# A change to a kernel

A Trainium2 kernel in raw Bass. Each change is traced through the code before it is run; then its result is given, and at the end why.

## The inputs

The reference program's inputs, by name, type and shape:

~~~text
L0_attn_h: float32 [4, 1024, 128]
L0_attn_ln_w: float32 [2, 128]
L0_attn_ln_b: float32 [2, 128]
L0_attn_Wk: float32 [2, 128, 128]
L0_attn_Wv: float32 [2, 128, 128]
L0_attn_Wr: float32 [2, 128, 128]
L0_attn_Wo: float32 [2, 128, 128]
L0_ffn_router_w: float32 [128, 8]
L0_ffn_router_b: float32 [8]
L0_ffn_w_c_fc: float32 [8, 128, 512]
L0_ffn_b_c_fc: float32 [8, 1, 512]
L0_ffn_w_gate: float32 [8, 128, 512]
L0_ffn_b_gate: float32 [8, 1, 512]
L0_ffn_w_c_proj: float32 [8, 512, 128]
L0_ffn_b_c_proj: float32 [8, 1, 128]
~~~

## The kernel

This version passes the check below. Parts that the changes do not touch are left out, as marked.

~~~python
from contextlib import ExitStack
import numpy as np
import concourse.bass as bass
from concourse import mybir
ALU = mybir.AluOpType
ACT = mybir.ActivationFunctionType
AX = mybir.AxisListType
F32 = mybir.dt.float32
F32R = mybir.dt.float32r
BF16 = mybir.dt.bfloat16
U32 = mybir.dt.uint32
P = 128
B, T, L = 4, 1024, 2
TILES = T // P
HT = TILES // 2
HALF = HT * P
E, K, H = 8, 2, 512
HC = H // P
CAP = int(1.2 * K * T // E)
COLS = CAP + CAP % 2
PART = 104
PARTS = 3
SLOTS = PART * PARTS
GROUPS = -(-E * SLOTS // (4 * P))
ROWS = GROUPS * 4 * P
POINTS = E * HC
FAR = float(1 << 20)
EPS = 1e-5
DECAY = 0.95
assert CAP <= COLS <= SLOTS and L == 2 and K == 2
# ... lines 31 to 58 stand in the diff
TENSOR_ROUTE = {1: [("turn", 4)], 2: [("logits", 0)], 3: [("turn", 5)], 4: [("logits", 1)], 6: [("count", 0)]}
SCALAR_MIX = {9: [("turned", 0)], 10: [("kr", 0)], 11: [("turned", 1)], 12: [("kr", 1)],
              17: [("turned", 2)], 18: [("kr", 2)], 19: [("turned", 3)], 20: [("kr", 3)]}
SCALAR_ROUTE = {1: [("turned", 4)], 3: [("turned", 5)], 5: [("lead", 0)]}
VECTOR_MIX = {5: [("stats", 0), ("stats", 1)], 7: [("norm", 0)], 8: [("norm", 1)], 11: [("mix", 0)], 12: [("mix", 1)],
              13: [("add", 0), ("stats", 2)], 15: [("add", 1), ("stats", 3), ("norm", 2)], 16: [("norm", 3)],
              19: [("mix", 2)], 20: [("mix", 3)], 21: [("add", 2), ("stats", 4)], 23: [("add", 3), ("stats", 5)]}
VECTOR_ROUTE = {0: [("norm", 4), ("norm", 5)], 3: [("top", 0)], 4: [("top", 1), ("choice", 0)], 6: [("rows", 0)]}
VECTOR_COMBINE = {6: [("gather_sum", 0)], 8: [("final_norm", 0)], 10: [("gather_sum", 1)], 13: [("final_norm", 1)]}
POOL_MIX = {6: [("rstd", 0), ("rstd", 1)], 14: [("rstd", 2)], 15: [("rstd", 3)], 17: [("skip_sum", 0)],
            22: [("rstd", 4), ("rstd", 5)]}
POOL_ROUTE = {5: [("shares", 0)], **{10 + j: [("scatter", j)] for j in range(8)}}
POOL_COMBINE = {**{1 + j: [("gather", j)] for j in range(8)}, 7: [("final_rstd", 0), ("gather", 6)],
                11: [("final_rstd", 1)]}
# ... lines 73 to 81 stand in the diff
    return b > 0
def time_mix_moe(nc, h, ln_w, ln_b, Wk, Wv, Wr, Wo, router_w, router_b, w_fc, b_fc, w_gate, b_gate,
                 w_proj, b_proj, out):
    with ExitStack() as ctx:
        def sb(name, shape, dt=F32):
            return ctx.enter_context(nc.sbuf_tensor(name, shape, dt))
        def sem(name):
            return ctx.enter_context(nc.semaphore(name))
        ident = sb("ident", [P, P])
        upto = sb("upto", [P, P], BF16)
        ones = sb("ones", [P, P], BF16)
        decay = sb("decay", [P, HALF])
        power = sb("power", [P, HT])
        expert_id = sb("expert_id", [P, TILES * K * E])
        expert_base = sb("expert_base", [P, TILES * K * E])
        lnw_sb = sb("lnw_sb", [P, L])
        lnb_sb = sb("lnb_sb", [P, L])
        w_mix = sb("w_mix", [P, 4 * L, P])
        router_sb = sb("router_sb", [P, E])
        rbias_sb = sb("rbias_sb", [P, E])
        fc_hi = sb("fc_hi", [P, E, H], F32R)
        fc_lo = sb("fc_lo", [P, E, H], F32R)
        gate_hi = sb("gate_hi", [P, E, H], F32R)
        gate_lo = sb("gate_lo", [P, E, H], F32R)
        proj_sb = sb("proj_sb", [P, E, HC, P])
        bfc_sb = sb("bfc_sb", [P, E, HC])
        bgate_sb = sb("bgate_sb", [P, E, HC])
        bproj_sb = sb("bproj_sb", [P, E, P])
# ... lines 110 to 112 left out
        stats = sb("stats", [P, 2, 3, TILES, 6])
        moments = sb("moments", [P, 2, 3, TILES, 2])
        shifted = sb("shifted", [P, 2, 3, TILES])
        rstd = sb("rstd", [P, 2, 3, TILES])
        normT = sb("normT", [P, T])
        kv_sb = sb("kv_sb", [P, T])
        state = sb("state", [P, T])
        mixed = sb("mixed", [P, T])
# ... lines 121 to 134 left out
        row_from = sb("row_from", [P, RING, TILES * K], U32)
# ... lines 136 to 142 left out
        picked = sb("picked", [P, TILES, K, P])
        w_raw = picked[:, 0:L * 2, :, :].rearrange("p (w l) k d -> p (w l k) d", l=L)
        w_in = prod[:, :, :, :].rearrange("p r c s -> p r (c s)")[:, :, 0:2 * H]
        y_stats = sb("y_stats", [P, TILES, 6])
        y_moments = sb("y_moments", [P, TILES, 2])
        y_shifted = sb("y_shifted", [P, TILES])
        y_rstd = sb("y_rstd", [P, TILES])
# ... lines 150 to 159 stand in the diff
        bproj_in = sem("bproj_in")
        x_loaded = [sem(f"x_loaded{i}") for i in range(2)]
        weights_turned = sem("weights_turned")
# ... lines 163 to 169 left out
        turned_sb = [sem("turned_sb"), sem("turned_sb_last")]
# ... lines 171 to 173 left out
        k_copied = sem("k_copied")
        r_copied = sem("r_copied")
        kv_made = sem("kv_made")
# ... lines 177 to 181 left out
        logits_made = sem("logits_made")
        logits_copied = sem("logits_copied")
# ... lines 184 to 191 left out
        rows_made = sem("rows_made")
# ... lines 193 to 199 left out
        slots_loaded = [sem(f"slots_loaded{g}") for g in range(GROUPS)]
        slots_turned = sem("slots_turned")
        slots_high = sem("slots_high")
        slots_copied = sem("slots_copied")
        weights_high = sem("weights_high")
        weights_split = sem("weights_split")
# ... lines 206 to 228 left out
        def _(sp):
            def load_x(b):
                if b >= 2:
                    sp.wait_ge(normed_made[1], nth(b - 2, 2, 2))
                sp.dma_start(x_in[:, b % 2, :, :], h_view[b]).then_inc(x_loaded[b % 2], 16)
            def load_expert(e):
                if e >= 2:
                    sp.wait_ge(weights_split, e - 1)
                sp.dma_start(w_in[:, e % 2, 0:H], w_gate[e]).then_inc(expert_weights_in[e % 2], 16)
                sp.dma_start(w_in[:, e % 2, H:2 * H], w_fc[e]).then_inc(expert_weights_in[e % 2], 16)
            def load_slots(b, groups):
                for g in groups:
                    if g == 0:
                        sp.wait_ge(scattered, nth(b, 16 * TILES * K, 16 * TILES * K))
                        if later(b):
                            sp.wait_ge(slots_turned, nth(b - 1, GROUPS, GROUPS))
                        else:
                            sp.wait_ge(rows_zeroed, 16 * GROUPS)
                    elif g >= SLOT_RING:
                        sp.wait_ge(slots_turned, nth(b, GROUPS, g - SLOT_RING + 1))
                    sp.dma_start(slot_x[:, g % SLOT_RING, :, :], slot_view[g]).then_inc(slots_loaded[g], 16)
            def store_expert(b, e):
                if e == 0 and later(b):
                    for i in range(2):
                        sp.wait_ge(gathered[i], nth(b - 1, 16 * TILES, 16 * TILES))
                sp.wait_ge(o_copied, nth(b, E, e + 1))
                i = (b * E + e) % OUT_RING
                sp.dma_start(expert_view[e], o_sb[:, i, :, :]).then_inc(o_stored[i], 16)
            def store_out(b):
                for i in range(2):
                    sp.wait_ge(y_normed, nth(b, 2, i + 1))
                    sp.dma_start(out_view[b][:, HT * i:HT * i + HT, :],
                                 picked[:, HT * i:HT * i + HT, 0, :]).then_inc(out_stored, 16)
            def period(b):
                for e in range(E):
                    store_expert(b, e)
                    if e == 1 and b + 3 < B:
# ... lines 266 to 268 left out
                    if e == 4 and b + 1 < B:
                        load_slots(b + 1, range(SLOT_RING))
                if b + 1 < B:
                    load_slots(b + 1, range(SLOT_RING, GROUPS))
            load_x(0)
# ... lines 274 to 287 stand in the diff
            store_out(B - 1)
            sp.wait_ge(out_stored, nth(B, 32, 0))
        @block.tensor
        def _(pe):
# ... lines 292 to 331 stand in the diff
            def out(b, n):
                c = step(b, n)
                pe.wait_ge(mixed_made, c)
# ... lines 335 to 338 left out
                for j in range(HT):
                    mm = nc.tensor.matmul(ps_o[:, P * j:P * j + P],
                                          mixed[:, HALF * (n % 2) + P * j:HALF * (n % 2) + P * j + P],
                                          w_mix[:, 3 * L + n // 2, :], start=True, stop=True)
# ... lines 343 to 367 stand in the diff
                    rest = TILES - 1 - j
                    for k in range(K):
                        nc.tensor.matmul(counts[:, j + 1:TILES, k, :], ones[:, :],
                                         chosen[:, j:j + 1, k, :].to_broadcast([P, rest, E]),
                                         start=False, stop=False, skip_group_check=True)
                for j in range(TILES):
                    mm = nc.tensor.matmul(counts[:, :, 1, :], ones[:, :],
                                          chosen[:, j:j + 1, 0, :].to_broadcast([P, TILES, E]),
                                          start=False, stop=(j == TILES - 1), skip_group_check=True)
                mm.then_inc(counts_made, 1)
            stages = {"turn": turn, "kvr": kvr, "out": out, "logits": logits, "count": count}
# ... lines 379 to 387 stand in the diff
                    if later(b):
                        pe.wait_ge(slots_copied, nth(b - 1, GROUPS, GROUPS))
                elif g >= 3:
                    pe.wait_ge(slots_copied, nth(b, GROUPS, g - 2))
                    if b + 1 < B:
                        if g == 3:
                            pe.wait_ge(turned_sb[1], step(b + 1, 5))
                        else:
                            pe.wait_ge(rows_made, b + 2)
                for j in range(4):
                    mm = nc.tensor.transpose(bank[g % 3][:, P * j:P * j + P], slot_x[:, g % SLOT_RING, j, :], ident[:, :])
                mm.then_inc(slots_turned, 1)
            def hidden_pair(b, e, j):
                c = e * HC + j
                cols = slice(e * SLOTS, e * SLOTS + COLS)
                chunk = slice(P * j, P * j + P)
                if j == 0:
# ... lines 405 to 410 stand in the diff
                    ps = pair[c % 2][which][:, 0:COLS]
                    nc.tensor.matmul(ps, hi[:, e, chunk], slotT_hi[:, cols], start=True, stop=False)
                    nc.tensor.matmul(ps, hi[:, e, chunk], slotT_lo[:, cols], start=False, stop=False)
                    nc.tensor.matmul(ps, lo[:, e, chunk], slotT_hi[:, cols], start=False, stop=True).then_inc(made, 1)
            def project(b, e):
                pe.wait_ge(hidden_made, nth(b, 2 * E, 2 * e + 2))
                if not later(b) and e == 0:
                    pe.wait_ge(proj_in, 16 * E)
                if e or later(b):
                    pe.wait_ge(o_copied, nth(b, E, e))
                pe.wait_ge(x_added, outs[0])
                for i in range(PARTS):
                    for c in range(HC):
                        mm = nc.tensor.matmul(ps_o[0:PART, P * i:P * i + P],
                                              hidden[:, e % 2, c, PART * i:PART * i + PART], proj_sb[:, e, c, :],
                                              start=(c == 0), stop=(c == HC - 1))
                mm.then_inc(o_made, 1)
                projects[0] += 1
            def period(b):
                for point in range(POINTS):
# ... lines 431 to 434 left out
                    if b + 1 < B:
                        for name, n in TENSOR_ROUTE.get(point, ()):
                            stages[name](b + 1, n)
                    if point in (7, 8):
                        turn_slots(b, point - 4)
                    if b + 2 < B:
                        for name, n in TENSOR_MIX.get(point, ()):
                            stages[name](b + 2, n)
                project(b, E - 1)
                if b + 1 < B:
                    for g in range(3):
                        turn_slots(b + 1, g)
            pe.wait_ge(consts_made, 6)
            pe.wait_ge(mix_weights_in, 16 * 4)
            for i in range(4 * L):
# ... lines 450 to 456 stand in the diff
                turn_slots(0, g)
            for b in range(B):
                period(b)
        @block.scalar
        def _(act):
            def turned(b, n):
# ... lines 463 to 492 stand in the diff
                    act.wait_ge(share_made, nth(b - 1, 1, 1))
                nc.scalar.activation(gap_t[:, :], gap[:, :], ACT.Tanh, scale=0.5).then_inc(gap_turned, 1)
            stages = {"turned": turned, "kr": kr, "lead": lead}
            def copy_slots(b, g):
                act.wait_ge(slots_turned, nth(b, GROUPS, g + 1))
                if later(b):
                    act.wait_ge(h_made, nth(b - 1, POINTS, POINTS))
                nc.scalar.activation(slotT_hi[:, 4 * P * g:4 * P * g + 4 * P], bank[g % 3][:, :], ACT.Copy)\
                  .then_inc(slots_high, 1)
            def high(e, _):
                act.wait_ge(expert_weights_in[e % 2], 32 * (e // 2 + 1))
                nc.scalar.activation(gate_hi[:, e, :], w_in[:, e % 2, 0:H], ACT.Copy)
                nc.scalar.activation(fc_hi[:, e, :], w_in[:, e % 2, H:2 * H], ACT.Copy).then_inc(weights_high, 1)
# ... lines 506 to 511 stand in the diff
                                     bias=bgate_sb[:, e, j:j + 1]).then_inc(g_copied, 1)
            def silu(b, e, i):
                act.wait_ge(prod_made, nth(b, POINTS, e * HC + 2 * i + 2))
                if e >= 2 or later(b):
# ... lines 516 to 518 left out
            stages["high"] = high
            def period(b):
                for point in range(POINTS):
# ... lines 522 to 527 left out
                    if b + 1 < B:
                        for name, n in SCALAR_ROUTE.get(point, ()):
                            stages[name](b + 1, n)
                    if point in (7, 8):
                        copy_slots(b, point - 4)
                    if b + 2 < B:
                        for name, n in SCALAR_MIX.get(point, ()):
                            stages[name](b + 2, n)
                silu(b, E - 1, 1)
                if b + 1 < B:
                    for g in range(3):
                        copy_slots(b + 1, g)
# ... lines 540 to 554 stand in the diff
                                     bank[i][:, :].rearrange("p (w d) -> p w d", w=4), ACT.Copy)\
                  .then_inc(weights_copied, 1)
            for name, b, n in SCALAR_HEAD:
                stages[name](b, n)
            for g in range(3):
                copy_slots(0, g)
            for b in range(B):
                period(b)
        @block.vector
        def _(dve):
            def source_of(b, n):
                return (x_in, x_mid, x_in)[n // 2][:, b % 2, :, :]
            def stats_of(b, n):
                norm, half = divmod(n, 2)
                r, last = b % 2, n // 4
                if n == 0:
                    dve.wait_ge(x_loaded[r], 16 * (b // 2 + 1))
                if norm > 0:
                    dve.wait_ge(x_added, step(b, n - 2))
                if b >= 2:
                    dve.wait_ge(normed_made[last], step(b - 2, n))
                for j in range(HT * half, HT * half + HT):
                    i = nc.vector.bn_stats(stats[:, r, norm, j, :], source_of(b, n)[:, j, :])
                i.then_inc(stats_made[last], 1)
                dve.wait_ge(stats_made[last], step(b, n))
                for j in range(HT * half, HT * half + HT):
                    i = nc.vector.bn_aggr(moments[:, r, norm, j, :], stats[:, r, norm, j, :])
                i.then_inc(moments_made[last], 1)
            def norm_of(b, n):
                norm, half = divmod(n, 2)
                r, last = b % 2, n // 4
                dve.wait_ge(rstd_made[last], step(b, n))
                if not last and step(b, n) > 2:
                    dve.wait_ge(turned_ps[0], step(b, n) - 2)
                if last and b >= RING:
                    dve.wait_ge(y_made, nth(b - RING, 2, 2))
                dve.wait_ge(moments_made[last], step(b, n))
                dst = x_ln[:, b % RING, :, :] if last else normed
                for j in range(HT * half, HT * half + HT):
                    i = nc.vector.tensor_scalar(dst[:, j, :], source_of(b, n)[:, j, :], moments[:, r, norm, j, 0:1],
                                                rstd[:, r, norm, j:j + 1], ALU.subtract, ALU.mult)
                i.then_inc(normed_made[last], 1)
            def mix(b, n):
                lo, hi = HALF * (n % 2), HALF * (n % 2) + HALF
# ... lines 599 to 605 stand in the diff
                nc.vector.tensor_tensor_scan(state[:, lo:hi], decay[:, :], kv_sb[:, lo:hi],
                                             state[:, lo - 1:lo] if n % 2 else 0.0, ALU.mult, ALU.add)\
                  .then_inc(state_made, 1)
                dve.wait_ge(r_copied, c)
                dve.wait_ge(state_made, c)
                nc.vector.scalar_tensor_tensor(mixed[:, lo:hi], mixed[:, lo:hi], 1.0, state[:, lo:hi],
                                               ALU.add, ALU.mult).then_inc(mixed_made, 1)
            def add(b, n):
                layer, half = divmod(n, 2)
                tiles = slice(HT * half, HT * half + HT)
                src = x_in[:, b % 2, tiles, :]
                dve.wait_ge(out_made, step(b, n))
                if layer == 0:
                    if b >= 2:
                        dve.wait_ge(skip_made, b - 1)
                        dve.wait_ge(normed_made[0], step(b - 2, 2 + half))
                    dst = x_mid[:, b % 2, tiles, :]
                else:
                    dve.wait_ge(skip_made, b + 1)
# ... lines 625 to 636 stand in the diff
                nc.vector.tensor_tensor(slotT_lo[:, cols], bank[g % 3][:, :], slotT_hi[:, cols].bitcast(F32),
# ... lines 638 to 649 stand in the diff
                if later(b):
                    dve.wait_ge(gap_made, nth(b - 1, 1, 1))
                for j in tiles:
                    i = nc.vector.max(top_v[:, j, :], logit[:, j, :])
                i.then_inc(top_made, 1)
                dve.wait_ge(top_made, nth(b, 2, half + 1))
                if later(b):
# ... lines 657 to 660 left out
            def choice(b, _):
                dve.wait_ge(top_made, nth(b, 2, 2))
                if later(b):
                    dve.wait_ge(gap_turned, nth(b - 1, 1, 1))
                nc.vector.tensor_tensor(gap[:, :], top_v[:, :, 0:1].rearrange("p j o -> p (j o)"),
                                        top_v[:, :, 1:2].rearrange("p j o -> p (j o)"), ALU.subtract)\
                  .then_inc(gap_made, 1)
                dve.wait_ge(top_index_made, nth(b, 2, 2))
                if later(b):
                    dve.wait_ge(chosen_made, nth(b - 1, 1, 1))
                nc.vector.tensor_copy(top_f[:, :, :], top_i[:, :, 0:K]).then_inc(top_copied, 1)
                dve.wait_ge(top_copied, nth(b, 1, 1))
                dve.wait_ge(consts_made, 6)
                if later(b):
                    dve.wait_ge(rows_made, nth(b - 1, 1, 1))
                nc.vector.tensor_tensor(
                    chosen[:, :, :, :].rearrange("p j k e -> p (j k) e"),
                    expert_id[:, :].rearrange("p (c e) -> p c e", e=E),
# ... lines 679 to 685 stand in the diff
                nc.vector.scalar_tensor_tensor(row_in[:, :], counts, float(CAP), expert_base[:, :],
                                               ALU.min, ALU.add).then_inc(rows_step, 1)
                nc.vector.tensor_scalar(row_far[:, :], counts, float(CAP), FAR, ALU.is_gt, ALU.mult)\
                  .then_inc(rows_step, 1)
                dve.wait_ge(rows_step, nth(b, 5, 2))
                nc.vector.tensor_tensor(row_both[:, 0, :, :], row_in[:, :].rearrange("p (c e) -> p c e", e=E),
                                        picks, ALU.mult).then_inc(rows_step, 1)
                nc.vector.tensor_tensor(row_far[:, :], row_far[:, :], row_in[:, :], ALU.add).then_inc(rows_step, 1)
                dve.wait_ge(rows_step, nth(b, 5, 4))
                nc.vector.tensor_tensor(row_both[:, 1, :, :], row_far[:, :].rearrange("p (c e) -> p c e", e=E),
                                        picks, ALU.mult).then_inc(rows_step, 1)
                dve.wait_ge(rows_step, nth(b, 5, 5))
                nc.vector.tensor_reduce(row_f[:, :, :].rearrange("p w c -> p (w c)"),
                                        row_both[:, :, :, :].rearrange("p w c e -> p (w c) e"), AX.X, ALU.add)\
# ... lines 700 to 703 left out
                        dve.wait_ge(gathered[i], nth(b - RING, 16 * TILES, 16 * TILES))
                if later(b):
                    dve.wait_ge(scattered, nth(b - 1, 16 * TILES * K, 16 * TILES * K))
# ... lines 707 to 713 stand in the diff
                for j in range(HT * half, HT * half + HT):
                    i = nc.vector.scalar_tensor_tensor(picked[:, j, 0, :], picked[:, j, 0, :], share[:, b % RING, j, 0:1],
                                                       x_ln[:, b % RING, j, :], ALU.mult, ALU.add)
                i.then_inc(part_made, 1)
                dve.wait_ge(part_made, nth(b, 2, half + 1))
                for j in range(HT * half, HT * half + HT):
                    i = nc.vector.scalar_tensor_tensor(picked[:, j, 1, :], picked[:, j, 1, :], share[:, b % RING, j, 1:2],
                                                       picked[:, j, 0, :], ALU.mult, ALU.add)
                i.then_inc(y_made, 1)
                dve.wait_ge(y_made, nth(b, 2, half + 1))
                for j in range(HT * half, HT * half + HT):
                    i = nc.vector.bn_stats(y_stats[:, j, :], picked[:, j, 1, :])
                i.then_inc(y_stats_made, 1)
                dve.wait_ge(y_stats_made, nth(b, 2, half + 1))
                for j in range(HT * half, HT * half + HT):
                    i = nc.vector.bn_aggr(y_moments[:, j, :], y_stats[:, j, :])
                i.then_inc(y_moments_made, 1)
            def final_norm(b, half):
                dve.wait_ge(y_rstd_made, nth(b, 2, half + 1))
                dve.wait_ge(y_moments_made, nth(b, 2, half + 1))
                for j in range(HT * half, HT * half + HT):
                    i = nc.vector.tensor_scalar(picked[:, j, 0, :], picked[:, j, 1, :], y_moments[:, j, 0:1],
                                                y_rstd[:, j:j + 1], ALU.subtract, ALU.mult)
                i.then_inc(y_normed, 1)
            combine_stages = {"gather_sum": gather_sum, "final_norm": final_norm}
            def product(b, e, j):
# ... lines 740 to 745 stand in the diff
                                               gate_s[:, c % 2, :], ALU.add, ALU.mult).then_inc(prod_made, 1)
            def copy_out(b, e):
                dve.wait_ge(o_made, nth(b, E, e + 1))
                dve.wait_ge(bproj_in, 16)
# ... lines 750 to 752 left out
                nc.vector.tensor_tensor(o_sb[:, c % OUT_RING, :, :],
                                        ps_o[0:PART, 0:PARTS * P].rearrange("p (i d) -> p i d", d=P),
                                        bproj_sb[0:PART, e:e + 1, :].to_broadcast([PART, PARTS, P]), ALU.add)\
                  .then_inc(o_copied, 1)
            def period(b):
                for point in range(POINTS):
                    e, j = divmod(point, HC)
                    if b < B:
# ... lines 761 to 779 left out
            nc.vector.memset(decay[:, :], DECAY).then_inc(vector_consts, 1)
# ... lines 781 to 789 left out
        def _(pool):
            def rstd_of(b, n):
                norm, half = divmod(n, 2)
                r, last = b % 2, n // 4
                tiles = slice(HT * half, HT * half + HT)
                pool.wait_ge(moments_made[last], step(b, n))
                nc.gpsimd.tensor_scalar(shifted[:, r, norm, tiles],
                                        moments[:, r, norm, tiles, 1:2].rearrange("p j o -> p (j o)"),
                                        EPS, None, ALU.add).then_inc(shifted_made[last], 1)
                pool.wait_ge(shifted_made[last], step(b, n))
                nc.gpsimd.tensor_tensor(rstd[:, r, norm, tiles], shifted[:, r, norm, tiles], power[:, :], ALU.pow)\
                  .then_inc(rstd_made[last], 1)
            def skip_sum(b, _):
                pool.wait_ge(x_added, step(b, 1))
                nc.gpsimd.tensor_tensor(x_in[:, b % 2, :, :], x_in[:, b % 2, :, :], x_mid[:, b % 2, :, :], ALU.add)\
                  .then_inc(skip_made, 1)
            def shares(b, _):
# ... lines 807 to 809 left out
                nc.gpsimd.tensor_scalar(share[:, b % RING, :, 0:1].rearrange("p j o -> p (j o)"), gap_t[:, :], 0.5, 0.5,
                                        ALU.mult, ALU.add)
                nc.gpsimd.tensor_scalar(share[:, b % RING, :, 1:2].rearrange("p j o -> p (j o)"), gap_t[:, :], -0.5, 0.5,
                                        ALU.mult, ALU.add).then_inc(share_made, 1)
            def scatter(b, j):
                if j == 0:
                    pool.wait_ge(rows_made, nth(b, 1, 1))
                    pool.wait_ge(normed_made[1], step(b, 5))
                    if later(b):
                        for g in range(GROUPS):
                            pool.wait_ge(slots_loaded[g], nth(b - 1, 16, 16))
                    else:
                        pool.wait_ge(rows_zeroed, 16 * GROUPS)
                for k in range(K):
                    c = j * K + k
                    nc.gpsimd.indirect_dma_start(
# ... lines 826 to 832 stand in the diff
                    for i in range(OUT_RING):
                        pool.wait_ge(o_stored[i], 16 * stored(b, i))
                    if later(b):
# ... lines 836 to 841 stand in the diff
                        out=picked[:, j, k, :], out_offset=None, in_=expert_rows,
                        in_offset=bass.IndirectOffsetOnAxis(ap=row_from[:, b % RING, c:c + 1], axis=0),
                        bounds_check=E * SLOTS - 1, oob_is_err=False).then_inc(gathered[half], 16)
            def final_rstd(b, half):
                tiles = slice(HT * half, HT * half + HT)
                pool.wait_ge(y_moments_made, nth(b, 2, half + 1))
                if later(b):
                    pool.wait_ge(y_normed, nth(b - 1, 2, 2))
                nc.gpsimd.tensor_scalar(y_shifted[:, tiles],
                                        y_moments[:, tiles, 1:2].rearrange("p j o -> p (j o)"),
                                        EPS, None, ALU.add).then_inc(y_shifted_made, 1)
# ... lines 853 to 868 left out
            nc.gpsimd.memset(ident[:, :], 0.0).then_inc(pool_consts, 1)
            nc.gpsimd.memset(ones[:, :], 1.0).then_inc(consts_made, 1)
            nc.gpsimd.memset(power[:, :], -0.5).then_inc(consts_made, 1)
            nc.gpsimd.memset(upto[:, :], 1.0).then_inc(pool_consts, 1)
# ... lines 873 to 902 left out
~~~

## The check

Each version is built for the chip and then run in the instruction-level simulator with its race detector on. The run must end, and the outputs must be finite and agree with the reference within bounds. A version can fail by a data race, a semaphore race, a deadlock, NaN or inf, wrong values, a read of memory that it has not written, or a refusal by the build. The simulator fills memory that was never written with NaN and refuses most reads of bytes that still belong to an earlier tile.

## Change 1, to the kernel above

~~~diff
--- before.py
+++ after.py
@@ -31,28 +31,29 @@
 RING = 3
 OUT_RING = 3
 SLOT_RING = 3
-MIX_ORDER = [(b, n) for layer in range(L) for b in range(2) for n in (2 * layer, 2 * layer + 1)] + \
-            [(b, n) for b in range(2, B) for n in range(4)]
-TENSOR_HEAD = [("turn", 0, 0), ("kvr", 0, 0), ("turn", 0, 1), ("kvr", 0, 1), ("turn", 1, 0), ("kvr", 1, 0), ("out", 0, 0),
-               ("turn", 1, 1), ("kvr", 1, 1), ("out", 0, 1), ("turn", 0, 2), ("kvr", 0, 2), ("out", 1, 0),
-               ("turn", 0, 3), ("kvr", 0, 3), ("out", 1, 1), ("turn", 1, 2), ("kvr", 1, 2), ("out", 0, 2),
-               ("turn", 1, 3), ("kvr", 1, 3), ("out", 0, 3), ("turn", 0, 4), ("logits", 0, 0), ("out", 1, 2),
-               ("turn", 0, 5), ("logits", 0, 1), ("out", 1, 3), ("count", 0, 0)]
-SCALAR_HEAD = [("turned", 0, 0), ("kr", 0, 0), ("turned", 0, 1), ("kr", 0, 1), ("turned", 1, 0), ("kr", 1, 0),
-               ("turned", 1, 1), ("kr", 1, 1), ("turned", 0, 2), ("kr", 0, 2), ("turned", 0, 3), ("kr", 0, 3),
-               ("turned", 1, 2), ("kr", 1, 2), ("turned", 1, 3), ("kr", 1, 3), ("turned", 0, 4), ("turned", 0, 5),
-               ("lead", 0, 0)] + [("high", e, 0) for e in range(8)]
-VECTOR_HEAD = [("stats", 0, 0), ("stats", 0, 1), ("norm", 0, 0), ("norm", 0, 1), ("stats", 1, 0), ("stats", 1, 1),
-               ("norm", 1, 0), ("mix", 0, 0), ("norm", 1, 1), ("mix", 0, 1), ("add", 0, 0), ("stats", 0, 2),
-               ("mix", 1, 0), ("norm", 0, 2), ("add", 0, 1), ("stats", 0, 3), ("mix", 1, 1), ("norm", 0, 3),
-               ("add", 1, 0), ("stats", 1, 2), ("mix", 0, 2), ("norm", 1, 2), ("add", 1, 1), ("stats", 1, 3),
-               ("mix", 0, 3), ("norm", 1, 3), ("add", 0, 2), ("stats", 0, 4), ("mix", 1, 2), ("norm", 0, 4),
-               ("add", 0, 3), ("stats", 0, 5), ("mix", 1, 3), ("norm", 0, 5), ("top", 0, 0), ("add", 1, 2),
-               ("stats", 1, 4), ("top", 0, 1), ("choice", 0, 0), ("add", 1, 3), ("stats", 1, 5), ("rows", 0, 0)] + \
-              [("low", e, 0) for e in range(8)]
-POOL_HEAD = [("rstd", 0, 0), ("rstd", 0, 1), ("rstd", 1, 0), ("rstd", 1, 1), ("rstd", 0, 2), ("rstd", 0, 3),
-             ("skip_sum", 0, 0), ("rstd", 1, 2), ("rstd", 1, 3), ("rstd", 0, 4), ("skip_sum", 1, 0), ("rstd", 0, 5),
-             ("shares", 0, 0)] + [("scatter", 0, j) for j in range(8)] + [("rstd", 1, 4), ("rstd", 1, 5)]
+TENSOR_HEAD = [("turn", 0, 0), ("kvr", 0, 0), ("turn", 0, 1), ("kvr", 0, 1), ("out", 0, 0), ("out", 0, 1),
+               ("turn", 0, 2), ("kvr", 0, 2), ("turn", 0, 3), ("kvr", 0, 3), ("turn", 1, 0), ("kvr", 1, 0),
+               ("out", 0, 2), ("out", 0, 3), ("turn", 1, 1), ("turn", 0, 4), ("kvr", 1, 1), ("turn", 0, 5),
+               ("logits", 0, 0), ("logits", 0, 1), ("out", 1, 0), ("count", 0, 0), ("out", 1, 1), ("turn", 1, 2),
+               ("kvr", 1, 2), ("turn", 1, 3), ("kvr", 1, 3), ("out", 1, 2), ("out", 1, 3)]
+SCALAR_HEAD = [("turned", 0, 0), ("kr", 0, 0), ("turned", 0, 1), ("kr", 0, 1), ("high", 0, 0), ("high", 1, 0),
+               ("turned", 0, 2), ("kr", 0, 2), ("turned", 0, 3), ("kr", 0, 3), ("high", 2, 0), ("turned", 1, 0),
+               ("kr", 1, 0), ("high", 3, 0), ("turned", 1, 1), ("turned", 0, 4), ("kr", 1, 1), ("turned", 0, 5),
+               ("high", 4, 0), ("lead", 0, 0), ("high", 5, 0), ("high", 6, 0), ("turned", 1, 2), ("kr", 1, 2),
+               ("high", 7, 0), ("turned", 1, 3), ("kr", 1, 3)]
+VECTOR_HEAD = [("stats", 0, 0), ("stats", 0, 1), ("norm", 0, 0), ("norm", 0, 1),
+               ("mix", 0, 0), ("mix", 0, 1), ("add", 0, 0), ("stats", 0, 2), ("add", 0, 1), ("norm", 0, 2),
+               ("stats", 0, 3), ("norm", 0, 3), ("stats", 1, 0), ("stats", 1, 1), ("norm", 1, 0), ("norm", 1, 1), ("mix", 0, 2), ("mix", 0, 3), ("add", 0, 2),
+               ("stats", 0, 4), ("mix", 1, 0), ("add", 0, 3), ("norm", 0, 4), ("stats", 0, 5), ("mix", 1, 1),
+               ("norm", 0, 5), ("top", 0, 0), ("top", 0, 1), ("choice", 0, 0), ("add", 1, 0), ("stats", 1, 2),
+               ("rows", 0, 0), ("add", 1, 1), ("stats", 1, 3), ("norm", 1, 2), ("norm", 1, 3), ("mix", 1, 2),
+               ("mix", 1, 3), ("add", 1, 2), ("stats", 1, 4), ("add", 1, 3), ("stats", 1, 5)]
+POOL_HEAD = [("rstd", 0, 0), ("rstd", 0, 1), ("low", 0, 0), ("low", 1, 0),
+             ("rstd", 0, 2), ("rstd", 0, 3), ("rstd", 1, 0), ("rstd", 1, 1), ("skip_sum", 0, 0), ("low", 2, 0), ("rstd", 0, 4), ("low", 3, 0),
+             ("rstd", 0, 5), ("low", 4, 0), ("shares", 0, 0), ("low", 5, 0), ("rstd", 1, 2), ("rstd", 1, 3),
+             ("scatter", 0, 0), ("scatter", 0, 1), ("low", 6, 0), ("low", 7, 0), ("skip_sum", 1, 0), ("scatter", 0, 2),
+             ("scatter", 0, 3), ("scatter", 0, 4), ("scatter", 0, 5), ("scatter", 0, 6), ("scatter", 0, 7),
+             ("rstd", 1, 4), ("rstd", 1, 5)]
 TENSOR_MIX = {9: [("turn", 0)], 10: [("kvr", 0)], 11: [("turn", 1)], 12: [("kvr", 1)], 13: [("out", 0)],
               15: [("out", 1)], 17: [("turn", 2)], 18: [("kvr", 2)], 19: [("turn", 3)], 20: [("kvr", 3)],
               21: [("out", 2)], 23: [("out", 3)]}
@@ -73,9 +74,11 @@
 def nth(b, per, k):
     return b * per + k
 def step(b, n):
-    return MIX_ORDER.index((b, n)) + 1 if n < 4 else nth(b, 2, n - 3)
+    return nth(b, 4, n + 1) if n < 4 else nth(b, 2, n - 3)
 def mixed_by(b):
-    return 4 * max(b + 1, 2)
+    return 4 * (max(b, 1) + 1)
+def banks_between(b):
+    return 2 if b < 2 else 1
 def stored(b, i):
     return len([c for c in range(E * (b + 1)) if c % OUT_RING == i])
 def later(b):
@@ -150,10 +153,19 @@
         pair = [[ctx.enter_context(nc.psum_tensor(f"pair{i}{n}", [P, 512], F32)) for n in "gh"] for i in range(2)]
         ps_o = ctx.enter_context(nc.psum_tensor("ps_o", [P, 512], F32))
         bank = [ctx.enter_context(nc.psum_tensor(f"bank{i}", [P, 512], F32)) for i in range(3)]
+        def mix_banks(b, n):
+            if banks_between(b) == 2 and n % 2:
+                return pair[0][0], pair[0][1], pair[1][0]
+            return bank
+        def route_banks(b):
+            return (pair[1][1],) * 3 if b == 0 else bank
+        def route_turned(b):
+            return picked[:, HT:TILES, :, :].rearrange("p j k d -> p (j k d)") if b == 0 else normT
         slot_rows = nc.dram_tensor("slot_rows", [ROWS, P], F32, kind="Internal").ap()
         expert_rows = nc.dram_tensor("expert_rows", [E * SLOTS, P], F32, kind="Internal").ap()
         consts_made = sem("consts_made")
         mix_weights_in = sem("mix_weights_in")
+        ln_in = sem("ln_in")
         small_in = sem("small_in")
         expert_weights_in = [sem(f"expert_weights_in{i}") for i in range(2)]
         proj_in = sem("proj_in")
@@ -274,14 +286,23 @@
             load_x(1)
             load_expert(0)
             load_expert(1)
+            sp.dma_start(router_sb[:, :], router_w).then_inc(small_in, 16)
+            sp.dma_start(rbias_sb[:, :], router_b.partition_broadcast(P)).then_inc(small_in, 16)
             sp.wait_ge(zeroed, 1)
             for g in range(GROUPS):
                 sp.dma_start(slot_view[g], slot_x[:, 0, :, :]).then_inc(rows_zeroed, 16)
+            load_expert(2)
+            load_expert(3)
+            with nc.allow_non_contiguous_dma("per-feature columns"):
+                sp.dma_start(bfc_sb[:, :, :], b_fc.rearrange("e a (c p) -> p e (a c)", p=P)).then_inc(small_in, 16)
+                sp.dma_start(bgate_sb[:, :, :], b_gate.rearrange("e a (c p) -> p e (a c)", p=P)).then_inc(small_in, 16)
+            for e in range(4, E):
+                load_expert(e)
+            sp.dma_start(bproj_sb[:, :, :], b_proj.rearrange("e a d -> (e a d)").partition_broadcast(P))\
+              .then_inc(bproj_in, 16)
             for e in range(E):
                 sp.dma_start(proj_sb[:, e, :, :], w_proj[e].rearrange("(c p) d -> p c d", p=P)).then_inc(proj_in, 16)
             load_x(2)
-            for e in range(2, E):
-                load_expert(e)
             load_slots(0, range(GROUPS))
             for b in range(B):
                 period(b)
@@ -292,40 +313,43 @@
             def turn(b, n):
                 last = n // 4
                 pe.wait_ge(normed_made[last], step(b, n))
-                if not last and step(b, n) > 1:
-                    pe.wait_ge(r_copied, step(b, n) - 1)
+                between = banks_between(b)
+                if not last and step(b, n) > between:
+                    pe.wait_ge(r_copied, step(b, n) - between)
                 if n == 0 and b >= 2:
                     pe.wait_ge(turned_sb[1], step(b - 1, 5))
                     pe.wait_ge(slots_copied, nth(b - 2, GROUPS, 4))
-                if n == 4:
+                if n == 4 and later(b):
                     pe.wait_ge(r_copied, mixed_by(b))
-                    if later(b):
-                        pe.wait_ge(slots_copied, nth(b - 1, GROUPS, 1))
+                    pe.wait_ge(slots_copied, nth(b - 1, GROUPS, 1))
                 if n == 5:
                     pe.wait_ge(turned_sb[1], step(b, 4))
                 source = x_ln[:, b % RING, :, :] if last else normed
+                ps = (route_banks(b) if last else mix_banks(b, n))[0]
                 for j in range(HT):
-                    mm = nc.tensor.transpose(bank[0][:, P * j:P * j + P], source[:, HT * (n % 2) + j, :], ident[:, :])
+                    mm = nc.tensor.transpose(ps[:, P * j:P * j + P], source[:, HT * (n % 2) + j, :], ident[:, :])
                 mm.then_inc(turned_ps[last], 1)
             def kvr(b, n):
                 half = slice(HALF * (n % 2), HALF * (n % 2) + HALF)
                 layer = n // 2
                 c = step(b, n)
+                between = banks_between(b)
+                ps_r, ps_k, ps_v = mix_banks(b, n)
                 pe.wait_ge(turned_sb[0], c)
-                if c > 1:
-                    pe.wait_ge(k_copied, c - 1)
+                if c > between:
+                    pe.wait_ge(k_copied, c - between)
                 if n == 0 and b >= 2:
                     pe.wait_ge(rows_made, b)
                     pe.wait_ge(slots_copied, nth(b - 2, GROUPS, 5))
-                nc.tensor.matmul(bank[1][:, :], w_mix[:, layer, :], normT[:, half], start=True, stop=True)\
+                nc.tensor.matmul(ps_k[:, :], w_mix[:, layer, :], normT[:, half], start=True, stop=True)\
                   .then_inc(k_made, 1)
-                if c > 1:
-                    pe.wait_ge(kv_made, c - 1)
+                if c > between:
+                    pe.wait_ge(kv_made, c - between)
                 if n == 0 and b >= 2:
                     pe.wait_ge(logits_copied, nth(b - 1, 2, 2))
-                nc.tensor.matmul(bank[2][:, :], w_mix[:, L + layer, :], normT[:, half], start=True, stop=True)\
+                nc.tensor.matmul(ps_v[:, :], w_mix[:, L + layer, :], normT[:, half], start=True, stop=True)\
                   .then_inc(v_made, 1)
-                nc.tensor.matmul(bank[0][:, :], w_mix[:, 2 * L + layer, :], normT[:, half], start=True, stop=True)\
+                nc.tensor.matmul(ps_r[:, :], w_mix[:, 2 * L + layer, :], normT[:, half], start=True, stop=True)\
                   .then_inc(r_made, 1)
             outs = [0]
             projects = [0]
@@ -343,25 +367,29 @@
                 mm.then_inc(out_made, 1)
                 outs[0] += 1
             def logits(b, half):
+                pe.wait_ge(small_in, 16 * 4)
                 pe.wait_ge(turned_sb[1], step(b, 4 + half))
-                if half == 0:
+                if not later(b):
+                    pe.wait_ge(turned_sb[1], step(b, 5))
+                elif half == 0:
                     pe.wait_ge(kv_made, mixed_by(b))
-                    if later(b):
-                        pe.wait_ge(slots_copied, nth(b - 1, GROUPS, 3))
+                    pe.wait_ge(slots_copied, nth(b - 1, GROUPS, 3))
                 else:
                     pe.wait_ge(logits_copied, nth(b, 2, 1))
                 for j in range(HT):
-                    mm = nc.tensor.matmul(bank[2][:, E * j:E * j + E],
-                                          normT[:, HALF * half + P * j:HALF * half + P * j + P],
+                    t = HT * half + j
+                    mm = nc.tensor.matmul(route_banks(b)[2][:, E * t:E * t + E], route_turned(b)[:, P * t:P * t + P],
                                           router_sb[:, :], start=True, stop=True)
                 mm.then_inc(logits_made, 1)
             def count(b, _):
                 pe.wait_ge(chosen_made, nth(b, 1, 1))
-                pe.wait_ge(k_copied, mixed_by(b))
-                if later(b):
+                if later(b):
+                    pe.wait_ge(k_copied, mixed_by(b))
                     pe.wait_ge(slots_copied, nth(b - 1, GROUPS, 2))
-                counts = bank[1][:, 0:TILES * K * E].rearrange("p (j k e) -> p j k e", k=K, e=E)
-                nc.tensor.matmul(bank[1][:, 0:TILES * K * E], upto[:, :],
+                else:
+                    pe.wait_ge(logits_copied, nth(b, 2, 2))
+                counts = route_banks(b)[1][:, 0:TILES * K * E].rearrange("p (j k e) -> p j k e", k=K, e=E)
+                nc.tensor.matmul(route_banks(b)[1][:, 0:TILES * K * E], upto[:, :],
                                  chosen[:, :, :, :].rearrange("p j k e -> p (j k e)"),
                                  start=True, stop=False, skip_group_check=True)
                 for j in range(TILES - 1):
@@ -379,9 +407,9 @@
             def turn_slots(b, g):
                 pe.wait_ge(slots_loaded[g], nth(b, 16, 16))
                 if g == 0:
-                    pe.wait_ge(r_copied, min(mixed_by(b + 1), 4 * B) if later(b) else mixed_by(b))
-                    pe.wait_ge(k_copied, min(mixed_by(b + 1), 4 * B) if later(b) else mixed_by(b))
-                    pe.wait_ge(kv_made, min(mixed_by(b + 1), 4 * B) if later(b) else mixed_by(b))
+                    pe.wait_ge(r_copied, min(mixed_by(b + 1), 4 * B) if later(b) else mixed_by(0))
+                    pe.wait_ge(k_copied, min(mixed_by(b + 1), 4 * B) if later(b) else mixed_by(0))
+                    pe.wait_ge(kv_made, min(mixed_by(b + 1), 4 * B) if later(b) else mixed_by(0))
                     pe.wait_ge(turned_sb[1], step(b, 5))
                     pe.wait_ge(rows_made, b + 1)
                     pe.wait_ge(logits_copied, nth(b, 2, 2))
@@ -405,6 +433,10 @@
                     pe.wait_ge(slots_copied, nth(b, GROUPS, (e * SLOTS + COLS - 1) // (4 * P) + 1))
                     if not later(b):
                         pe.wait_ge(weights_split, e + 1)
+                if c == 0 and not later(b):
+                    for read in (r_copied, k_copied, kv_made):
+                        pe.wait_ge(read, nth(1, 4, 4))
+                    pe.wait_ge(rows_made, 1)
                 if c >= 2 or later(b):
                     pe.wait_ge(prod_made, nth(b, POINTS, c - 1))
                 for which, (hi, lo, made) in enumerate(((gate_hi, gate_lo, g_made), (fc_hi, fc_lo, h_made))):
@@ -450,7 +482,6 @@
                 mm = nc.tensor.transpose(bank[i // 4][:, P * (i % 4):P * (i % 4) + P], w_raw[:, i, :], ident[:, :])
             mm.then_inc(weights_turned, 1)
             pe.wait_ge(weights_copied, 2)
-            pe.wait_ge(small_in, 16 * 6)
             for name, b, n in TENSOR_HEAD:
                 stages[name](b, n)
             for g in range(3):
@@ -463,30 +494,32 @@
                 half = n % 2
                 last = n // 4
                 act.wait_ge(turned_ps[last], step(b, n))
-                if last:
+                if last and later(b):
                     act.wait_ge(r_made, mixed_by(b) - 1 + half)
-                elif step(b, n) > 2:
+                elif not last and step(b, n) > 2:
                     act.wait_ge(r_made, step(b, n) - 2)
                 if n < 2 and b >= 2:
                     act.wait_ge(logits_made, nth(b - 1, 2, half + 1))
-                dst = normT[:, HALF * half:HALF * half + HALF]
+                if last and not later(b):
+                    act.wait_ge(weights_turned, 1)
+                tokens = slice(HALF * half, HALF * half + HALF)
                 if not last:
-                    nc.scalar.activation(dst, bank[0][:, :], ACT.Identity, bias=lnb_sb[:, n // 2:n // 2 + 1],
+                    nc.scalar.activation(normT[:, tokens], mix_banks(b, n)[0][:, :], ACT.Identity, bias=lnb_sb[:, n // 2:n // 2 + 1],
                                          scale=lnw_sb[:, n // 2:n // 2 + 1]).then_inc(turned_sb[0], 1)
                 else:
-                    nc.scalar.activation(dst, bank[0][:, :], ACT.Copy).then_inc(turned_sb[1], 1)
+                    nc.scalar.activation(route_turned(b)[:, tokens], route_banks(b)[0][:, :], ACT.Copy).then_inc(turned_sb[1], 1)
             def kr(b, n):
                 half = slice(HALF * (n % 2), HALF * (n % 2) + HALF)
                 c = step(b, n)
                 act.wait_ge(k_made, c)
                 if c > 2:
                     act.wait_ge(state_made, c - 2)
-                nc.scalar.activation(kv_sb[:, half], bank[1][:, :], ACT.Copy, scale=(1.0 - DECAY) / 2)\
+                nc.scalar.activation(kv_sb[:, half], mix_banks(b, n)[1][:, :], ACT.Copy, scale=(1.0 - DECAY) / 2)\
                   .then_inc(k_copied, 1)
                 act.wait_ge(r_made, c)
                 if c > 2:
                     act.wait_ge(out_made, c - 2)
-                nc.scalar.activation(mixed[:, half], bank[0][:, :], ACT.Tanh, scale=0.5).then_inc(r_copied, 1)
+                nc.scalar.activation(mixed[:, half], mix_banks(b, n)[0][:, :], ACT.Tanh, scale=0.5).then_inc(r_copied, 1)
             def lead(b, _):
                 act.wait_ge(gap_made, nth(b, 1, 1))
                 if later(b):
@@ -506,6 +539,8 @@
             def gate_copy(b, e, j):
                 c = e * HC + j
                 act.wait_ge(g_made, nth(b, POINTS, c + 1))
+                if c == 0 and not later(b):
+                    act.wait_ge(small_in, 16 * 4)
                 if c >= 2 or later(b):
                     act.wait_ge(prod_made, nth(b, POINTS, c - 1))
                 nc.scalar.activation(gate_s[:, c % 2, :], pair[c % 2][0][:, 0:COLS], ACT.Identity,
@@ -540,15 +575,9 @@
             for i, w in enumerate((Wk, Wv, Wr, Wo)):
                 act.dma_start(w_raw[:, L * i:L * i + L, :], w.rearrange("l e d -> e l d")).then_inc(mix_weights_in, 16)
             with nc.allow_non_contiguous_dma("per-feature columns"):
-                act.dma_start(lnw_sb[:, :], ln_w.rearrange("l d -> d l")).then_inc(small_in, 16)
-                act.dma_start(lnb_sb[:, :], ln_b.rearrange("l d -> d l")).then_inc(small_in, 16)
-                act.dma_start(bfc_sb[:, :, :], b_fc.rearrange("e a (c p) -> p e (a c)", p=P)).then_inc(small_in, 16)
-                act.dma_start(bgate_sb[:, :, :], b_gate.rearrange("e a (c p) -> p e (a c)", p=P)).then_inc(small_in, 16)
-            act.dma_start(router_sb[:, :], router_w).then_inc(small_in, 16)
-            act.dma_start(rbias_sb[:, :], router_b.partition_broadcast(P)).then_inc(small_in, 16)
-            act.dma_start(bproj_sb[:, :, :], b_proj.rearrange("e a d -> (e a d)").partition_broadcast(P))\
-               .then_inc(bproj_in, 16)
-            act.wait_ge(small_in, 16 * 6)
+                act.dma_start(lnw_sb[:, :], ln_w.rearrange("l d -> d l")).then_inc(ln_in, 16)
+                act.dma_start(lnb_sb[:, :], ln_b.rearrange("l d -> d l")).then_inc(ln_in, 16)
+            act.wait_ge(ln_in, 32)
             act.wait_ge(weights_turned, 1)
             for i in range(2):
                 nc.scalar.activation(w_mix[:, 4 * i:4 * i + 4, :],
@@ -599,7 +628,7 @@
                 c = step(b, n)
                 dve.wait_ge(k_copied, c)
                 dve.wait_ge(v_made, c)
-                nc.vector.tensor_tensor(kv_sb[:, lo:hi], bank[2][:, :], kv_sb[:, lo:hi], ALU.mult).then_inc(kv_made, 1)
+                nc.vector.tensor_tensor(kv_sb[:, lo:hi], mix_banks(b, n)[2][:, :], kv_sb[:, lo:hi], ALU.mult).then_inc(kv_made, 1)
                 dve.wait_ge(kv_made, c)
                 if c > 1:
                     dve.wait_ge(mixed_made, c - 1)
@@ -625,12 +654,6 @@
                     dst = src
                 nc.vector.tensor_tensor(dst, src, ps_o[:, :].rearrange("p (j d) -> p j d", d=P), ALU.add)\
                   .then_inc(x_added, 1)
-            def low(e, _):
-                dve.wait_ge(weights_high, e + 1)
-                nc.vector.tensor_tensor(gate_lo[:, e, :], w_in[:, e % 2, 0:H], gate_hi[:, e, :].bitcast(F32),
-                                        ALU.subtract)
-                nc.vector.tensor_tensor(fc_lo[:, e, :], w_in[:, e % 2, H:2 * H], fc_hi[:, e, :].bitcast(F32),
-                                        ALU.subtract).then_inc(weights_split, 1)
             def slots_low(b, g):
                 cols = slice(4 * P * g, 4 * P * g + 4 * P)
                 dve.wait_ge(slots_high, nth(b, GROUPS, g + 1))
@@ -638,12 +661,13 @@
                                         ALU.subtract).then_inc(slots_copied, 1)
             def top(b, half):
                 tiles = range(HT * half, HT * half + HT)
-                dve.wait_ge(small_in, 16 * 6)
-                dve.wait_ge(logits_made, nth(b, 2, half + 1))
+                dve.wait_ge(small_in, 16 * 4)
+                dve.wait_ge(logits_made, nth(b, 2, half + 1 if later(b) else 2))
                 if later(b):
                     dve.wait_ge(top_index_made, nth(b - 1, 2, half + 1))
                 nc.vector.tensor_tensor(logit[:, HT * half:HT * half + HT, :],
-                                        bank[2][:, 0:HT * E].rearrange("p (j e) -> p j e", e=E),
+                                        route_banks(b)[2][:, HT * E * half:HT * E * half + HT * E]
+                                        .rearrange("p (j e) -> p j e", e=E),
                                         rbias_sb[:, :].rearrange("p (o e) -> p o e", o=1).to_broadcast([P, HT, E]),
                                         ALU.add).then_inc(logits_copied, 1)
                 dve.wait_ge(logits_copied, nth(b, 2, half + 1))
@@ -679,7 +703,7 @@
                     top_f[:, :, :].rearrange("p j (k o) -> p (j k) o", o=1).to_broadcast([P, TILES * K, E]),
                     ALU.is_equal).then_inc(chosen_made, 1)
             def rows(b, _):
-                counts = bank[1][:, 0:TILES * K * E]
+                counts = route_banks(b)[1][:, 0:TILES * K * E]
                 picks = chosen[:, :, :, :].rearrange("p j k e -> p (j k) e")
                 dve.wait_ge(counts_made, nth(b, 1, 1))
                 dve.wait_ge(chosen_made, nth(b, 1, 1))
@@ -707,7 +731,7 @@
                 nc.vector.tensor_copy(row_from[:, b % RING, :], row_f[:, 0, :])
                 nc.vector.tensor_copy(row_to[:, :], row_f[:, 1, :]).then_inc(rows_made, 1)
             stages = {"stats": stats_of, "norm": norm_of, "mix": mix, "add": add, "top": top,
-                      "choice": choice, "rows": rows, "low": low}
+                      "choice": choice, "rows": rows}
             def gather_sum(b, half):
                 dve.wait_ge(gathered[half], nth(b, 16 * TILES, 16 * TILES))
                 dve.wait_ge(share_made, nth(b, 1, 1))
@@ -740,6 +764,8 @@
                 c = e * HC + j
                 dve.wait_ge(h_made, nth(b, POINTS, c + 1))
                 dve.wait_ge(g_copied, nth(b, POINTS, c + 1))
+                if c == 0 and not later(b):
+                    dve.wait_ge(weights_split, E)
                 if j == 0 and (e >= 2 or later(b)):
                     dve.wait_ge(hidden_made, nth(b, 2 * E, 2 * e - 2))
                 nc.vector.scalar_tensor_tensor(prod[:, e % 2, j, :], pair[c % 2][1][:, 0:COLS], bfc_sb[:, e, j:j + 1],
@@ -826,7 +852,13 @@
                         out=slot_rows, out_offset=bass.IndirectOffsetOnAxis(ap=row_to[:, c:c + 1], axis=0),
                         in_=x_ln[:, b % RING, j, :], in_offset=None, bounds_check=ROWS - 1, oob_is_err=False)\
                       .then_inc(scattered, 16)
-            stages = {"rstd": rstd_of, "skip_sum": skip_sum, "shares": shares, "scatter": scatter}
+            def low(e, _):
+                pool.wait_ge(weights_high, e + 1)
+                nc.gpsimd.tensor_tensor(gate_lo[:, e, :], w_in[:, e % 2, 0:H], gate_hi[:, e, :].bitcast(F32),
+                                        ALU.subtract)
+                nc.gpsimd.tensor_tensor(fc_lo[:, e, :], w_in[:, e % 2, H:2 * H], fc_hi[:, e, :].bitcast(F32),
+                                        ALU.subtract).then_inc(weights_split, 1)
+            stages = {"low": low, "rstd": rstd_of, "skip_sum": skip_sum, "shares": shares, "scatter": scatter}
             def gather(b, j):
                 half = j // HT
                 if j == 0:
@@ -836,6 +868,7 @@
                         pool.wait_ge(out_stored, nth(b - 1, 32, 32))
                     else:
                         pool.wait_ge(weights_turned, 1)
+                        pool.wait_ge(logits_made, 2)
                 for k in range(K):
                     c = j * K + k
                     nc.gpsimd.indirect_dma_start(
~~~

### Trace

1. Hunks in order.
 - Head tables: batch 0 is issued ahead of batch 1, `high` is spread over the scalar head, and `low` moves to the Pool head.
 - `step`, `mixed_by` and `banks_between` are renumbered or new.
 - `mix_banks`: odd n with b<2 takes pair[0][0], pair[0][1], pair[1][0]. `route_banks(0)` is pair[1][1] three times. `route_turned(0)` is picked tiles 4..7. `ln_in` is new.
 - SP: small loads, expert loads and bproj are issued here in a new order.
 - PE turn/kvr use distance `between`. logits writes columns E*t, count has new waits, and turn_slots(0) names mixed_by(0).
 - hidden_pair gains c==0 waits. The PE head wait on `small_in` goes.
 - ACT turned/kr use the new banks. gate_copy waits for small_in 64. The small ACT DMAs shrink to ln_w and ln_b.
 - DVE: mix uses the new bank, `low` goes, top and rows use the route bank, product waits `weights_split` at E.
 - Pool: `low` is added, and gather(0) waits `logits_made` 2.

2. Does `step` match every engine's order? It gives 4b+n+1: (0,0)..(0,3) = 1..4 and (1,0)..(1,3) = 5..8. PE turn runs 00,01,02,03,10,11,12,13, and kvr and out run in the same order. ACT turned and kr match. DVE stats, norm, mix and add match, and so does Pool rstd. The last-norm series is 04, 05, then 14, 15 everywhere. For b>=2 the old index already gave 4b+n+1. mixed_by gives 8, 8, 12, 16, as before. The counts are consistent.

3. Mix banks at distance 2. turn(0,2), step 3, writes bank[0] after `r_copied` 1, so kr(0,0) has read it. kvr(0,2) writes bank[1] after `k_copied` 1 and bank[2] after `kv_made` 1. Its r matmul follows `turned_sb[0]` 3, which ends the ACT read of the transposes. Odd n use the three pair banks with the same gaps, e.g. turn(1,3), step 8, waits `r_copied` 6. At the switch, turn(2,0) is step 9 with between 1 and waits `r_copied` 8; kvr(2,0) waits k and kv at 8. No two engines meet in a bank here.

4. SBUF halves. turned(b,n) writes a normT half after `r_made` step-2, whose matmul is last of the three reading that half. normed waits `turned_ps[0]` step-2. kv_sb waits `state_made` c-2, and mixed waits `out_made` c-2. In mix(0,1) the scan starts from state[lo-1]; `mixed_made` c-1 is step 1, the same batch's previous half. These distances hold.

5. Does pair[1][1] serve turn, logits and counts of batch 0 safely? turn(0,5) waits `turned_sb[1]` 1. Both logits wait `turned_sb[1]` 2, so no transpose is still unread. logits writes columns 8t: 0..31, then 32..63. top(0,0) reads this bank only after `logits_made` 2, so the second PE write cannot meet its read. count writes columns 0..127 after `logits_copied` 2. Its first matmul has start=True over all 128 columns, and later ones accumulate within them. rows reads after `counts_made`. The next writer is hidden_pair c=1, behind the c==0 wait `rows_made` 1.

6. For b>=1, logits half 1 now writes columns 32..63 of bank[2], and top reads `HT * E * half`, the same 32. Half 1 still waits `logits_copied` at nth(b, 2, 1), so the bank is quiet. The names agree.

7. hidden_pair c=0 writes pair[0][0] and pair[0][1]. The last readers there were kr (r, k) and mix (v in pair[1][0]). The loop waits all three at nth(1,4,4)=8, which covers (1,3). Closed.

8. route_turned(0): picked[:, 4:8] is 4·2·128 = 1024 floats, exactly T. w_raw is tiles 0..3, so it is disjoint, and `weights_turned` is waited as well. logits(0) reads at 128t, the token order written. The next visible writer is gather(0), which waits `logits_made` 2; both logits stages are then complete. normT is no longer written by batch 0's route, so dropping the r_made wait for b=0 costs nothing. For b=1, turned(1,4) waits r_made 7 and half 1 waits 8, so normT is free.

9. Moved loads. `small_in` collects router, rbias, bfc and bgate: 64, and every wait is for 64, so no partial count is used. Router is read after PE's wait, rbias after top's, and bfc by product on DVE after top's. bgate is waited in gate_copy at c==0. lnw and lnb are covered by `act.wait_ge(ln_in, 32)` before the head. bproj keeps `bproj_in`.

10. Pool `low`. It waits `weights_high` e+1, posted by the second ACT copy, and reads SBUF only. The Trainium skill bars GpSimd from PSUM, and none is touched. Output F32R with F32 inputs is the type mix DVE used; the skill does not say anything against it on Pool. The gate subtract carries no increment. By the GPSIMD page each core takes instructions in turn and completion needs all eight cores, so the fc subtract's completion covers it; neither reads the other's output. w_in aliases prod. With `low` off DVE, product at c==0 waits `weights_split` 8, and that implies all high reads too.

11. expert_weights_in: load_expert(2) waits `weights_split` 1, which follows the ACT wait for 32 on that semaphore. load_expert(3) waits 2, and load 7 waits 6. No increment overtakes a wait.

12. Can the heads lock? Small path: logits(0,0) needs small_in 64, behind load 3, which needs split 2. Pool has low 0 and 1 right after rstd(0,1), and ACT has high 0 and 1 after kr(0,1). No circle there.
 ACT high 2 needs split 1. kr(1,0) needs `out_made` 3; PE has kvr(1,0) then out(0,2), which needs mix(0,2). DVE reaches mix(0,2) after norm(1,1), whose `turned_ps[0]` 4 comes from turn(0,3), earlier on PE. Good.
 turned(1,1) needs turn(1,1), behind out(0,3), which needs add(0,2) (PSUM reuse lines partly left out) and mix(0,3), both early. turn(0,4) needs norm(0,4): DVE passes mix(1,0) using kr(1,0), and Pool passes skip_sum(0), low 2, rstd(0,4). turned(0,4) then lets ACT reach kr(1,1), which uses kvr(1,1) and out_made 4. mix(1,1), norm(0,5), turn(0,5), turned(0,5) follow; rstd(0,5) stands behind low 3, and high 3 is already done.

13. Later part. lead(0) needs choice(0), after top and logits. low 4 needs high 4, ahead of lead. shares(0) then low 5 (high 5 after lead) precede rstd(1,2), and norm(1,2) follows rows(0) and add(1,1). high 6 needs split 5, from low 4. turned(1,2) and kr(1,2) follow; high 7 needs split 6, from low 5. Pool: scatter 0 and 1 need rows_made 1, then low 6, low 7, then skip_sum(1) on x_added 6. add(1,2) waits skip_made 2, while turned(1,3) and mix(1,3) do not depend on it. rstd(1,4) comes after scatter 7, with nothing waiting back.
 SP reaches load_x(2) on normed_made[1] 2, then slots on 16 scatters. turn_slots(0,0) waits 8s, produced by the heads. No cycle appears.

14. Lines 335 to 338 and 853 to 868 are left out. The printed wait in project and the matching out/add order give no conflict.

15. Weighing: no fault is followed to a failure. The riskiest new access is product's write to prod over w_in while Pool's low may still read it, closed by `dve.wait_ge(weights_split, E)`. Second is the shared pair[1][1], closed by `logits_made` 2 in top and `rows_made` 1 in hidden_pair. The forecast is that the version will pass, with residual doubt over unseen uses of picked.

Verdict before the run: it passes the check (chance of passing: 87 in 100).

### Result

The version passed the check.

## Why change 1 passed

A near version deadlocked:

~~~text
DeadlockException: Deadlock detected!
simulate(): machine quiescent with 18 timeline(s) still parked — deadlock:
  core 0 I-2336: parked on SemWait { wait: SyncWait { sync_type: semaphore, id: 122, ant_name: Some("turned_ps"), wait_mode: sem_ge_imm, wait_value: Some(3), wait_reg: None }, receive_overhead_ns: 4 }
  core 0 I-259: parked on SemWait { wait: SyncWait { sync_type: semaphore, id: 120, ant_name: Some("normed_made"), wait_mode: sem_ge_imm, wait_value: Some(3), wait_reg: None }, receive_overhead_ns: 12 }
[cut]
~~~

From that version to this one:

~~~diff
--- before.py
+++ after.py
@@ -32,6 +32,6 @@
 OUT_RING = 3
 SLOT_RING = 3
-TENSOR_HEAD = [("turn", 0, 0), ("kvr", 0, 0), ("turn", 0, 1), ("kvr", 0, 1), ("out", 0, 0), ("turn", 0, 2),
-               ("out", 0, 1), ("kvr", 0, 2), ("turn", 0, 3), ("kvr", 0, 3), ("turn", 1, 0), ("kvr", 1, 0),
+TENSOR_HEAD = [("turn", 0, 0), ("kvr", 0, 0), ("turn", 0, 1), ("kvr", 0, 1), ("out", 0, 0), ("out", 0, 1),
+               ("turn", 0, 2), ("kvr", 0, 2), ("turn", 0, 3), ("kvr", 0, 3), ("turn", 1, 0), ("kvr", 1, 0),
                ("out", 0, 2), ("out", 0, 3), ("turn", 1, 1), ("turn", 0, 4), ("kvr", 1, 1), ("turn", 0, 5),
                ("logits", 0, 0), ("logits", 0, 1), ("out", 1, 0), ("count", 0, 0), ("out", 1, 1), ("turn", 1, 2),
~~~

The easiest place to break was the order of the batch 0 stages across two engines. `VECTOR_HEAD` puts `("add", 0, 1)` before `("norm", 0, 2)`. `add` waits `out_made` at `step(b, n)`, here 2, which only PE stage `("out", 0, 1)` supplies. `turn(0, 2)` waits `normed_made[last]` at 3, which only `norm(0, 2)` supplies. PE must therefore issue `("out", 0, 1)` before `("turn", 0, 2)`, and this version does: `("out", 0, 0), ("out", 0, 1),` and then `("turn", 0, 2)`.

The near version had `("turn", 0, 2)` ahead of `("out", 0, 1)`. PE stopped at the turn, `out_made` stayed at 1, and DVE stopped in `add(0, 1)` before reaching the norm. The message fits: I-259 is parked on `normed_made` at 3, likely `turn(0, 2)` on PE. I-2336 is parked on `turned_ps` at 3, likely `turned(0, 2)` on ScalarE. The DVE wait falls in the cut part. The rule comes from the code, since each stage list is one in-order program, and the message confirms it: `machine quiescent`. `mix(0, 1)`, which `out(0, 1)` needs, stands before `add(0, 1)` on DVE, so the new order closes no other cycle there.

The trace in hindsight. The forecast was right. Steps 12 and 13 decided it by walking the head tables; the counts recomputed (`out_made` 3 and 4, `turned_ps[0]` 4, splits 1, 2, 5 and 6) agree with the code. Step 12 starts its mix path at `kr(1, 0)` and passes over the tightest edge, `out(0, 1)` before `turn(0, 2)`, where the near version locked. Step 15 ranks the `prod` alias first and leaves this edge out, so the real risk was only covered by the general claim "No cycle appears". Step 12 on `out(0, 3)` and step 14 rested partly on left-out lines. The pass settles, for the simulator, the heads, the new banks and Pool `low` into F32R; the chip was not run.

To carry over. When per-engine stage tables are reordered, take each adjacent pair on the engine that produces and check it against the consumer's table: if DVE runs `add(b, 1)` before `norm(b, 2)`, PE must run `out(b, 1)` before `turn(b, 2)`.
